# A change to a kernel

A Trainium2 kernel in raw Bass. Each change is traced through the code before it is run; then its result is given, and at the end why.

## The inputs

From the reference program:

~~~python
kernel_name = 'mk_decoder_postln_d1_seqx_r8_95b9ea'
~~~

The reference program's inputs, by name, type and shape:

~~~text
x: float32 [16, 56, 256]
ctx_2048: float32 [16, 1500, 256]
mask_BxS2_ik0: int32 [16, 1500]
L0_attn_Wq: float32 [256, 256]
L0_attn_bq: float32 [256]
L0_attn_Wk: float32 [256, 128]
L0_attn_bk: float32 [128]
L0_attn_Wv: float32 [256, 128]
L0_attn_bv: float32 [128]
L0_attn_Wo: float32 [256, 256]
L0_attn_bo: float32 [256]
L0_attn_Wr: float32 [256, 16]
L0_attn_br: float32 [16]
L0_xattn_Wq: float32 [256, 256]
L0_xattn_bq: float32 [256]
L0_xattn_Wk: float32 [256, 256]
L0_xattn_bk: float32 [256]
L0_xattn_Wv: float32 [256, 256]
L0_xattn_bv: float32 [256]
L0_xattn_Wo: float32 [256, 256]
L0_xattn_bo: float32 [256]
L0_xattn_ln_gamma: float32 [256]
L0_xattn_ln_beta: float32 [256]
L0_xattn_residual_scale: float32 []
L0_ffn_weight_up: float32 [1024, 256]
L0_ffn_weight_down: float32 [256, 1024]
L0_ffn_norm_weight: float32 [256]
L0_ffn_gamma: float32 [256]
~~~

## The kernel

This version passes the check below. Parts that the changes do not touch are left out, as marked.

~~~python
from contextlib import ExitStack
import numpy as np
import concourse.bass as bass
from concourse import mybir
F32 = mybir.dt.float32
F32R = mybir.dt.float32r
BF16 = mybir.dt.bfloat16
I32 = mybir.dt.int32
ALU = mybir.AluOpType
ACT = mybir.ActivationFunctionType
AX = mybir.AxisListType
B, SEQ, D = 16, 56, 256
CTX = 1500
NH, HD = 16, 16
NKV = 8
HID = 1024
TOPK = SEQ // 2
TILES = B // 2
SLOT = 64
KD = D // 128
CT = 125
NT = CTX // CT
NCH = 3
CH = CTX // NCH
TPC = NT // NCH
QUAD = 4 * SEQ
HQ = 2 * QUAD
SCALE = float(HD) ** -0.5
CLIP = 50.0
EXP_MAX = float(np.exp(np.float64(CLIP)))
EXP_MIN = float(np.exp(np.float64(-CLIP)))
NEG = -1e30
MAGIC = 1.5 * 2.0 ** 23
QB = 127.0
R_BQK, R_BO1, R_BO2, R_LNG, R_LNB, R_NW, R_FG = 0, 384, 640, 896, 1152, 1408, 1664
R_ALL = 1920
C_BV1, C_BQ2, C_BK2, C_BV2, C_BR, C_RS = 0, 2, 6, 8, 10, 11
C_ALL = 12
K_ID, K_D8, K_D4, K_DJ, K_DH, K_COS, K_SIN = 0, 128, 136, 140, 142, 158, 174
K_ALL = 190
LAG = 4
def spread(ap, axis, n):
    ap = ap.unsqueeze(axis)
    shape = list(ap.shape)
    shape[axis] = n
    return ap.to_broadcast(shape)
def build(nc, x, xT, ctxT, mask, w_qk, w_v, w_r, w_o, w_q2, w_k2, w_v2, w_o2, w_up, w_down,
          rows, cols, consts, out):
    with ExitStack() as ctx:
        def sb(name, shape, dt=F32):
            return ctx.enter_context(nc.sbuf_tensor(name, shape, dt))
        def sem(name):
            return ctx.enter_context(nc.semaphore(name))
        SC = ctx.enter_context(nc.psum_tensor("SC", [128, 2, 2, 512], F32))
        ACC = ctx.enter_context(nc.psum_tensor("ACC", [128, 2, 512], F32))
        W0 = ctx.enter_context(nc.psum_tensor("W0", [128, 512], F32))
        W1 = ctx.enter_context(nc.psum_tensor("W1", [128, 512], F32))
        W = [W0, W1]
        kc = sb("kc", [128, K_ALL])
        ident = kc[:, K_ID:K_ID + 128]
        d8 = kc[:, K_D8:K_D8 + 8]
        d4 = kc[:, K_D4:K_D4 + 4]
        dj = kc[:, K_DJ:K_DJ + 2]
        dh = kc[:, K_DH:K_DH + 16]
        rc = sb("rc", [128, R_ALL])
        cc = sb("cc", [128, C_ALL])
        ident_b = sb("ident_b", [128, 128], BF16)
        ones = sb("ones", [128, 64])
        ones_b = sb("ones_b", [64, 64], BF16)
        half = sb("half", [128, 1])
        mark = sb("mark", [1, 2])
        pbuf = sb("pbuf", [128, 4 * 2 * HQ])
        wqk, wv, wr, wo, wq2 = (
            pbuf[:, KD * o:KD * (o + n)].rearrange("p (k n) -> p k n", k=KD)
            for o, n in ((0, 384), (384, 128), (512, 32), (544, D), (800, 512)))
        wo2 = sb("wo2", [128, KD, D])
# ... lines 77 to 80 left out
        wup = sb("wup", [128, KD, HID], BF16)
        wdn = sb("wdn", [128, HID // 128, D], F32R)
        wsum = sb("wsum", [128, 2])
        wscale = sb("wscale", [128, 2])
        winv = sb("winv", [128, 2])
        sgam = sb("sgam", [128, D])
        nbr = sb("nbr", [128, 1])
        rs = sb("rs", [128, 1])
        mscale = sb("mscale", [CT, B * NT])
        mbias = sb("mbias", [CT, B * NT])
        x1_all = sb("x1_all", [128, TILES, D])
        q2_all = sb("q2_all", [128, TILES, 4, 128])
        oT_all = q2_all[:, :, 0:KD, :].rearrange("p t j n -> p j t n")
        craw = sb("craw", [128, 2, KD, CH])
        chi = sb("chi", [128, NCH, KD, CH], F32R)
        clo = sb("clo", [128, NCH, KD, CH], F32R)
        with ExitStack() as lent:
            early = lent.enter_context(nc.sbuf_tensor("early", [128, 2 * 4 * CTX], F32))
        kst = [sb(f"kst{i}", [128, 4, CTX], F32R) for i in range(2)]
# ... lines 100 to 110 left out
        def cut(n):
            i, o = at[0] // (NT * D), at[0] % (NT * D)
            if o + n > NT * D:
                i, o = i + 1, 0
            at[0] = i * NT * D + o + n
            return raw[i][:, o:o + n]
        early_at = [0]
        def cut_early(n):
            early_at[0] += n
            assert early_at[0] <= 8 * CTX
            return early[:, early_at[0] - n:early_at[0]]
        class Tile:
            pass
        T1 = [Tile(), Tile()]
# ... lines 125 to 150 left out
        T1[0].kbd, T1[0].pT, T1[0].vbd = kbd, pT, vbd
        T1[1].kbd = cut_early(2 * NKV * SEQ).rearrange("p (b n) -> p b n", b=2)
        T1[1].pT = cut_early(NKV * 128).rearrange("p (g n) -> p g n", g=NKV)
        T1[1].vbd = cut_early(2 * NKV * 32).rearrange("p (b g n) -> p b g n", b=2, g=NKV)
        for u in range(2):
            T1[u].negm = sb(f"negm{u}", [64, SEQ], BF16)
            T1[u].drop = cut_early(NH * SEQ // 2)[0:64, :].bitcast(BF16).rearrange("p (h k) -> p h k", h=NH)
        at[0] = 0
        oTb = cut(KD * 128).rearrange("p (j n) -> p j n", j=KD)
        x1c = cut(D)
        dl = cut(D)
        xb3 = cut(D)
        x2 = cut(D)
        xn = cut(D)
        xq = cut(D // 2).bitcast(BF16)
        xqT = cut(D // 2).bitcast(BF16).rearrange("p (j n) -> p j n", j=KD)
        z_half = cut(HID)
        th = cut(HID)
        y3 = cut(D)
        stats3 = cut(6)
        small = cut(16)
        hT_hi = kst[0][:, 0, 0:HID].rearrange("p (k n) -> p k n", k=8)
        hT_lo = kst[0][:, 1, 0:HID].rearrange("p (k n) -> p k n", k=8)
        up_raw, down_raw = (raw[i][:, 0:2 * HID] for i in range(2))
        wk_raw, wv_raw = (raw[0][:, 2 * HID + 512 * i:2 * HID + 512 * i + 512] for i in range(2))
        mski = kbd[0:CT, 0, 0:B * NT].bitcast(I32)
# ... lines 177 to 188 left out
        y_out = sem("y_out")
# ... lines 190 to 236 left out
        y1_rstd = sem("y1_rstd")
# ... lines 238 to 260 left out
        den_folded = sem("den_folded")
        rec_ready = sem("rec_ready")
        o2_ready = sem("o2_ready")
        o3_biased = sem("o3_biased")
        x1_copied = sem("x1_copied")
        d3_ready = sem("d3_ready")
        d3_steps = sem("d3_steps")
        v3_ready = sem("v3_ready")
        pow_done = sem("pow_done")
        xq_ready = sem("xq_ready")
        xqT_ready = sem("xqT_ready")
        xqT_copied = sem("xqT_copied")
        up_ready = sem("up_ready")
        z_ready = sem("z_ready")
        h_ready = sem("h_ready")
        hT_ready = sem("hT_ready")
        hThi_ready = sem("hThi_ready")
        hTlo_ready = sem("hTlo_ready")
        dn_ready = sem("dn_ready")
        y3_ready = sem("y3_ready")
        block = ctx.enter_context(nc.Block())
        @block.sync
        def _(sp):
            sp.dma_start(kc[:, :], consts).then_inc(const_in, 16)
            sp.dma_start(cc[:, :], cols).then_inc(const_in, 16)
            sp.dma_start(rc[:, :], rows.partition_broadcast(128)).then_inc(const_in, 16)
            sp.dma_start(wqk, w_qk.rearrange("(k p) n -> p k n", p=128)).then_inc(wself_in, 16)
            sp.dma_start(wv, w_v.rearrange("(k p) n -> p k n", p=128)).then_inc(wself_in, 16)
            sp.dma_start(wr, w_r.rearrange("(k p) n -> p k n", p=128)).then_inc(wself_in, 16)
            sp.dma_start(wo, w_o.rearrange("(k p) n -> p k n", p=128)).then_inc(wself_in, 16)
            sp.dma_start(wq2, w_q2.rearrange("(k p) n -> p k n", p=128)).then_inc(wself_in, 16)
            sp.dma_start(wo2[:, :, :], w_o2.rearrange("(k p) n -> p k n", p=128)).then_inc(wself_in, 16)
            sp.dma_start(mski, mask).then_inc(const_in, 16)
            sp.dma_start(wk_raw.rearrange("p (k n) -> p k n", k=KD),
                         w_k2.rearrange("(k p) n -> p k n", p=128)).then_inc(wk_in, 16)
            sp.dma_start(wv_raw.rearrange("p (k n) -> p k n", k=KD),
                         w_v2.rearrange("(k p) n -> p k n", p=128)).then_inc(wv_in, 16)
            sp.dma_start(up_raw.rearrange("p (k n) -> p k n", k=KD),
                         w_up.rearrange("(k p) n -> p k n", p=128)).then_inc(wup_in, 16)
            sp.dma_start(down_raw.rearrange("p (k n) -> p k n", k=HID // 128),
                         w_down.rearrange("(k p) n -> p k n", p=128)).then_inc(wdn_in, 16)
            def load_context(b, c, slot):
                sp.dma_start(craw[:, slot, :, :],
                             ctxT[bass.ds(b, 1), :, c * CH:(c + 1) * CH].rearrange(
                                 "o (k p) n -> p (o k) n", p=128)).then_inc(c_in[c], 16)
            for c in range(2):
                load_context(0, c, c)
            sp.wait_ge(wkv_split, 4)
            sp.wait_ge(wq_done, 2)
            for u in range(2):
                sp.dma_start(T1[u].xTt, xT[:, 128 * u:128 * u + 128].rearrange(
                    "(k p) n -> p k n", p=128)).then_inc(xT_in[u], 16)
                sp.dma_start(T1[u].xt, x[u, :, :]).then_inc(x_in[u], 16)
            with sp.Fori(1, TILES // 2) as r:
                for u in range(2):
                    sp.wait_ge(rv_ready, r * 2 + (u - 1))
                    sp.dma_start(T1[u].xTt, xT[:, bass.ds((r * 2 + u) * 128, 128)].rearrange(
                        "(k p) n -> p k n", p=128)).then_inc(xT_in[u], 16)
                for u in range(2):
                    sp.wait_ge(xb_ready, r * 2 + (u - 1))
                    sp.dma_start(T1[u].xt, x[bass.ds(r * 2 + u, 1), :, :].rearrange(
                        "o p n -> p (o n)")).then_inc(x_in[u], 16)
            def next_chunks(b, par, first=0):
                for c in range(first, NCH):
                    sp.wait_ge(clo_ready, b * NCH + (c - 1))
                    load_context(b, c, (par * NCH + c) % 2)
            next_chunks(0, 0, first=2)
            next_chunks(1, 1)
            with sp.Fori(1, TILES) as t:
                next_chunks(t * 2, 0)
                next_chunks(t * 2 + 1, 1)
            with sp.Fori(0, TILES) as t:
                sp.wait_ge(y3_ready, t + 1)
                for h in range(2):
                    sp.dma_start(out[bass.ds(t * 2 + h, 1), :, :].rearrange("o p n -> p (o n)"),
                                 y3[SLOT * h:SLOT * h + SEQ, :]).then_inc(y_out, 16)
            sp.wait_ge(y_out, 32 * TILES)
        @block.tensor
        def _(te):
            te.wait_ge(set_ones, 3)
            te.wait_ge(wq_abs, 2)
            te.matmul(W0[0:64, 0:2], ones[:, :], wsum[:, :], start=True, stop=True).then_inc(den_ready, 1)
            te.matmul(W0[64:128, 0:2], ones[:, :], wsum[:, :], start=True, stop=True).then_inc(wq_sum, 1)
            te.wait_ge(wq_mean, 1)
            def stage1(r, u, phase):
# ... lines 346 to 473 left out
            def weigh(n, par, i, prev=False):
                te.wait_ge(p2_clip, n * NT + (i + 1))
                te.wait_ge(v_ready, n * NT + (i + 1))
                if i == 0 and prev:
                    te.wait_ge(acc_read, n)
                for q in range(4):
                    mm = te.matmul(ACC[64 * (q % 2):64 * (q % 2) + 64, q // 2, 0:QUAD],
                                   v2[par][0:CT, i, 64 * q:64 * q + 64],
                                   p2[i % 3][:, QUAD * q:QUAD * q + QUAD],
                                   start=i == 0, stop=i == NT - 1)
                mm.then_inc(pv_done, 1)
            def denominators(n, project):
                te.wait_ge(p2_added, n * (NT - 1) + (NT - 1))
                if project:
                    te.wait_ge(v_ready, n * NT + (2 * NT + 1))
                for q in range(4):
                    mm = te.matmul(W0[64 * (q % 2):64 * (q % 2) + 64, QUAD * (q // 2):QUAD * (q // 2) + QUAD],
                                   ones[0:CT, :], psum2[:, QUAD * q:QUAD * q + QUAD], start=True, stop=True)
                mm.then_inc(den_ready, 1)
            def step(n, par, i, project, prev):
                scores(n, par, i, prev)
                if project:
                    kv_piece(n + 1, i, prev)
                if i >= 2:
                    weigh(n, par, i - 2, prev)
                elif prev:
                    weigh(n - 1, 1 - par, NT - 2 + i)
                if i == 2 and prev:
                    denominators(n - 1, project)
            def batch(n, par, project, project_next):
                for i in range(LAG, NT):
                    step(n, par, i, project, True)
                for i in range(LAG):
                    step(n + 1, 1 - par, i, project_next, True)
# ... lines 508 to 519 left out
            denominators(B - 1, False)
            te.wait_ge(o2_ready, B)
            te.wait_ge(wq_done, 2)
            with te.Fori(0, TILES) as t:
                te.wait_ge(o3_biased, t * 2 + 2)
                for k in range(KD):
                    mm = te.matmul(W0[:, 0:D], oTb[:, k, :], wo2[:, k, :], start=k == 0, stop=k == KD - 1)
                mm.then_inc(d3_ready, 1)
                te.wait_ge(xq_ready, t + 1)
                W1b = W1[:, 0:128].bitcast(BF16)
                for k in range(KD):
                    mm = te.transpose(W1b[:, 128 * k:128 * k + 128], xq[:, 128 * k:128 * k + 128], ident_b[:, :])
                mm.then_inc(xqT_ready, 1)
                te.wait_ge(xqT_copied, t + 1)
                for j in range(2):
                    for k in range(KD):
                        mm = te.matmul(SC[:, 0, j, :], xqT[:, k, :], wup[:, k, 512 * j:512 * j + 512],
                                       start=k == 0, stop=k == KD - 1)
                mm.then_inc(up_ready, 1)
                te.wait_ge(h_ready, t + 1)
                for k in range(8):
                    mm = te.transpose(SC[:, 1, k // 4, 128 * (k % 4):128 * (k % 4) + 128],
                                      th[:, 128 * k:128 * k + 128], ident)
                mm.then_inc(hT_ready, 1)
                te.wait_ge(hThi_ready, t + 1)
                for k in range(8):
                    te.matmul(ACC[:, 0, 0:D], hT_hi[:, k, :], wdn[:, k, :], start=k == 0, stop=False)
                te.wait_ge(hTlo_ready, t + 1)
                for k in range(8):
                    mm = te.matmul(ACC[:, 0, 0:D], hT_lo[:, k, :], wdn[:, k, :], start=False, stop=k == 7)
                mm.then_inc(dn_ready, 1)
        @block.scalar
        def _(se):
            def stage1(r, u, phase):
                t, m = r * 2 + u, T1[u]
                if phase == 0:
                    se.wait_ge(rv_ready, t + 1)
                    se.activation(m.er[0:64, :], m.W[1][0:64, 0:SLOT], ACT.Exp, bias=nbr[0:64, :], scale=-1.0)\
                      .then_inc(er_ready, 1)
                elif phase == 1:
                    se.wait_ge(qT_ready, t + 1)
                    se.copy(m.qT.rearrange("p j n -> p (j n)"), m.W[0][:, 0:256]).then_inc(qT_copied, 1)
                elif phase == 2:
                    se.wait_ge(s1_sub, t * 2 + 2)
                    se.activation(m.pe3, m.pe3, ACT.Exp, scale=SCALE).then_inc(p1_exp, 1)
                elif phase == 3:
                    se.wait_ge(pT_ready, t * 2 + 2)
                    se.copy(m.pT[:, 0:4, :].rearrange("p g n -> p (g n)"), m.W[0][:, :]).then_inc(pTa_copied, 1)
                elif phase == 4:
                    se.wait_ge(oT_ready, t + 1)
                    for j in range(2):
                        se.activation(m.oT[:, j, :], m.W[0][:, 128 * j:128 * j + 128], ACT.Identity,
                                      bias=cc[:, C_BV1 + j:C_BV1 + j + 1]).then_inc(oT_copied, 1)
                elif phase == 5:
                    se.wait_ge(x1T_ready, t + 1)
                    se.copy(m.x1T.rearrange("p j n -> p (j n)"), m.W[0][:, 0:256]).then_inc(x1T_copied, 1)
                elif phase == 6:
                    se.wait_ge(q2_ready, t + 1)
                    for q in range(4):
                        se.activation(q2_all[:, bass.ds(t, 1), q, :].rearrange("p o n -> p (o n)"),
                                      m.W[1][:, 128 * q:128 * q + 128], ACT.Identity,
                                      bias=cc[:, C_BQ2 + q:C_BQ2 + q + 1]).then_inc(q2_copied, 1)
# ... lines 582 to 601 left out
            def step(n, par, i, project, prev):
                se.wait_ge(s2_ready, n * NT + (i + 1))
                if i >= 3:
                    se.wait_ge(pv_done, n * NT + (i - 2))
                    se.wait_ge(p2_added, n * (NT - 1) + max(i - 3, 1))
                elif prev:
                    se.wait_ge(pv_done, n * NT + (i - 2))
                    se.wait_ge(p2_added, n * (NT - 1) + (i - 2))
                col = n * NT + i
                se.activation(p2[i % 3].rearrange("p (a n) -> p a n", a=2),
                              SC[0:CT, i % 2, :, 0:HQ], ACT.Exp,
                              bias=mbias[:, bass.ds(col, 1)], scale=mscale[:, bass.ds(col, 1)])\
                  .then_inc(p2_exp, 1)
                if project:
                    evacuate(n + 1, 1 - par, i, n * 9 + 9, n * 9 + 9)
            def batch(n, par, project, project_next):
                for i in range(LAG, NT):
                    step(n, par, i, project, True)
                for i in range(LAG):
                    step(n + 1, 1 - par, i, project_next, True)
# ... lines 622 to 630 left out
            for i in range(LAG, NT):
                step(B - 1, 1, i, False, True)
            se.wait_ge(o2_ready, B)
            with se.Fori(0, TILES) as t:
                for j in range(KD):
                    se.activation(oTb[:, j, :],
                                  oT_all[:, j, bass.ds(t, 1), :].rearrange("p o n -> p (o n)"), ACT.Identity,
                                  bias=cc[:, C_BV2 + j:C_BV2 + j + 1]).then_inc(o3_biased, 1)
                se.wait_ge(xqT_ready, t + 1)
                se.copy(xqT.rearrange("p j n -> p (j n)"), W1[:, 0:128].bitcast(BF16)).then_inc(xqT_copied, 1)
                se.wait_ge(up_ready, t + 1)
                se.activation(th.rearrange("p (a n) -> p a n", a=2), SC[:, 0, :, :], ACT.Tanh,
                              scale=small[:, 5:6]).then_inc(z_ready, 1)
                se.activation(z_half.rearrange("p (a n) -> p a n", a=2), SC[:, 0, :, :], ACT.Identity,
                              scale=small[:, 5:6]).then_inc(z_ready, 1)
                se.wait_ge(hT_ready, t + 1)
                se.copy(hT_hi.rearrange("p (a k) n -> p a (k n)", a=2), SC[:, 1, :, :]).then_inc(hThi_ready, 1)
                se.wait_ge(dn_ready, t + 1)
        @block.gpsimd
        def _(ge):
            ge.memset(ones[:, :], 1.0).then_inc(set_ones, 1)
            ge.memset(ones_b[:, :], 1.0).then_inc(set_ones, 1)
            ge.memset(half[:, :], -0.5).then_inc(set_ones, 1)
            ge.wait_ge(set_ones, 3)
            with ge.Fori(0, TILES // 2) as r:
                for u in range(2):
                    ge.wait_ge(negm_ready, r * 2 + (u + 1))
                    ge.tensor_tensor(T1[u].drop, spread(T1[u].negm[:, :], 1, NH),
                                     spread(dh[0:64, :], 2, SEQ), ALU.mult).then_inc(drop_ready, 1)
                for u in range(2):
                    ge.wait_ge(y1_veps, r * 2 + (u + 1))
                    ge.tensor_tensor(T1[u].rstd, T1[u].veps, half[:, :], ALU.pow).then_inc(y1_rstd, 1)
            def split_low(m, par, c):
                ge.wait_ge(chi_ready, m * NCH + (c + 1))
                ge.tensor_tensor(clo[:, c, :, :], craw[:, (par * NCH + c) % 2, :, :], chi[:, c, :, :].bitcast(F32), ALU.subtract)\
                  .then_inc(clo_ready, 1)
            def attend(n, par, prep0=True, prep1=True):
                for i in range(NT):
                    if i == 0 and prep0:
                        split_low(n + 1, 1 - par, 2)
                    if i == 4 and prep1:
                        split_low(n + 2, par, 0)
                    if i == 8 and prep1:
                        split_low(n + 2, par, 1)
                    if i >= 1:
                        ge.wait_ge(p2_clip, n * NT + (i + 1))
                        if i == 1:
                            ge.wait_ge(den_ready, n + 1)
                        if i >= 2:
                            ge.wait_ge(p2_added, n * (NT - 1) + (i - 1))
                        first = p2[0] if i == 1 else psum2
                        ge.tensor_tensor(psum2, first, p2[i % 3], ALU.add)\
                          .then_inc(p2_added, 1)
            for c in range(NCH):
                split_low(0, 0, c)
            split_low(1, 1, 0)
            split_low(1, 1, 1)
            with ge.Fori(0, TILES - 1) as t:
                attend(t * 2, 0)
                attend(t * 2 + 1, 1)
            attend(B - 2, 0, prep1=False)
            attend(B - 1, 1, prep0=False, prep1=False)
            with ge.Fori(0, TILES) as t:
                for s in range(4):
                    ge.wait_ge(v3_ready, t * 4 + (s + 1))
                    ge.tensor_tensor(small[:, 2:3], small[:, 1:2], half[:, :], ALU.pow).then_inc(pow_done, 1)
        @block.vector
        def _(ve):
            ve.wait_ge(const_in, 64)
            ve.tensor_copy(ident_b[:, :], ident)
            ve.memset(mark[:, :], 0.0)
            ve.tensor_scalar(nbr[:, :], cc[:, C_BR:C_BR + 1], -1.0, None, ALU.mult).then_inc(set_cols, 1)
            ve.tensor_scalar(rs[:, :], cc[:, C_RS:C_RS + 1], 0.0, 0.3, ALU.max, ALU.min).then_inc(set_cols, 1)
            ve.tensor_scalar(mbias[:, :], mski, 0.5, None, ALU.is_gt).then_inc(set_mask, 1)
            ve.wait_ge(set_mask, 1)
            ve.tensor_scalar(mscale[:, :], mbias[:, :], SCALE, None, ALU.mult)
            ve.tensor_scalar(mbias[:, :], mbias[:, :], CLIP, -CLIP, ALU.mult, ALU.add).then_inc(set_mask, 1)
            for hi, lo, r, arrived in ((wk_hi, wk_lo, wk_raw, wk_in), (wv_hi, wv_lo, wv_raw, wv_in)):
                ve.wait_ge(arrived, 16)
                r = r.rearrange("p (k n) -> p k n", k=KD)
                ve.tensor_copy(hi[:, :, :], r).then_inc(wkv_split, 1)
                ve.wait_ge(wkv_split, 1 if r is None else (1 if hi is wk_hi else 3))
                ve.tensor_tensor(lo[:, :, :], r, hi[:, :, :].bitcast(F32), ALU.subtract).then_inc(wkv_split, 1)
            for i, (r, arrived) in enumerate(((up_raw, wup_in), (down_raw, wdn_in))):
                ve.wait_ge(arrived, 16)
# ... lines 716 to 720 left out
            ve.wait_ge(wq_mean, 1)
            ve.reciprocal(winv[:, :], wscale[:, :]).then_inc(wq_inv, 1)
            ve.tensor_scalar(sgam[:, :], rc[:, R_FG:R_FG + D], wscale[:, 1:2], None, ALU.mult)
            ve.wait_ge(wq_inv, 1)
# ... lines 725 to 731 left out
            def wait_apart(semaphore, value):
                ve.wait_ge(semaphore, value)
                ve.tensor_copy(mark[:, 1:2], mark[:, 0:1])
# ... lines 735 to 825 left out
            def split_high(m, par, c):
                ve.wait_ge(c_in[c], m * 16 + 16)
                ve.tensor_copy(chi[:, c, :, :], craw[:, (par * NCH + c) % 2, :, :]).then_inc(chi_ready, 1)
# ... lines 829 to 856 left out
            def only_own(o, src):
                return ve.tensor_tensor(o.rearrange(h4, a=2, h=4), src, spread(spread(d4, 2, SEQ), 1, 2), ALU.mult)
            def fold(o, src):
                return ve.tensor_reduce(o.rearrange("p (a q) -> p a q", a=2),
                                        src.rearrange("p (a h q) -> p a q h", a=2, h=4), AX.X, ALU.add)
            def finish(n, t, b, part):
                if part == 0:
                    ve.wait_ge(pv_done, n * NT + NT)
                    only_own(accm, ACC[:, :, 0:QUAD].rearrange("p a (h q) -> p a h q", h=4)).then_inc(acc_read, 1)
                elif part == 1:
                    wait_apart(acc_read, n + 1)
                    fold(acc_own, accm).then_inc(acc_folded, 1)
                    ve.wait_ge(den_ready, n + 2)
                    only_own(denm, W0[:, 0:HQ].rearrange(h4, a=2, h=4)).then_inc(den_read, 1)
                    wait_apart(den_read, n + 1)
                    fold(den_own, denm).then_inc(den_folded, 1)
                elif part == 2:
                    ve.wait_ge(den_folded, n + 1)
                    ve.reciprocal(rec_own, den_own).then_inc(rec_ready, 1)
                else:
                    ve.wait_ge(acc_folded, n + 1)
                    ve.wait_ge(rec_ready, n + 1)
                    ve.tensor_tensor(oT_all[:, :, bass.ds(t, 1), SLOT * b:SLOT * b + SEQ].rearrange(
                                         "p a o q -> p (a o) q"),
                                     acc_own.rearrange("p (a q) -> p a q", a=2),
                                     rec_own.rearrange("p (a q) -> p a q", a=2), ALU.mult)\
                      .then_inc(o2_ready, 1)
            def step(n, t, b, i, next0, next1, prev=None):
                ve.wait_ge(p2_exp, n * NT + (i + 1))
                ve.tensor_scalar(p2[i % 3], p2[i % 3], EXP_MAX, EXP_MIN, ALU.min, ALU.max)\
                  .then_inc(p2_clip, 1)
                if i == 0 and next0:
                    split_high(n + 1, 1 - b, 2)
                if i == 4 and next1:
                    split_high(n + 2, b, 0)
                if i == 8 and next1:
                    split_high(n + 2, b, 1)
                if next0:
                    if 5 <= i < 9:
                        queries(n + 1, t if b == 0 else t + 1, 1 - b, 1 - b, i - 5)
                    keys_low(n + 1, 1 - b, i)
                if prev is not None:
                    for part in {1: (0,), 2: (1,), 3: (2, 3)}.get(i, ()):
                        finish(n - 1, *prev, part)
            def batch(n, t, b, next0, next1, next2):
                t1, b1 = (t, 1) if b == 0 else (t + 1, 0)
                for i in range(LAG, NT):
                    step(n, t, b, i, next0, next1)
                for i in range(LAG):
                    step(n + 1, t1, b1, i, next1, next2, prev=(t, b))
# ... lines 907 to 923 left out
            for part in range(4):
                finish(B - 1, TILES - 1, 1, part)
            K3 = 20
            def stage3(t):
                done = [0]
                def then(ins):
                    done[0] += 1
                    ins.then_inc(d3_steps, 1)
                    wait_apart(d3_steps, t * K3 + done[0])
                def layer_norm(o, v, s):
                    then(ve.bn_stats(stats3, v))
                    then(ve.bn_aggr(small[:, 6:8], stats3))
                    ve.tensor_scalar(small[:, 1:2], small[:, 7:8], 1e-5, None, ALU.add).then_inc(v3_ready, 1)
                    ve.wait_ge(pow_done, t * 4 + (s + 1))
                    return ve.tensor_scalar(o, v, small[:, 6:7], small[:, 2:3], ALU.subtract, ALU.mult)
                ve.tensor_tensor(xb3, x1_all[:, bass.ds(t, 1), :].rearrange("p o n -> p (o n)"),
                                 rc[:, R_LNB:R_LNB + D], ALU.add)
                ve.wait_ge(d3_ready, t + 1)
                then(ve.tensor_tensor(dl, W0[:, 0:D], rc[:, R_BO2:R_BO2 + D], ALU.add))
                then(ve.tensor_scalar(dl, dl, rs[:, :], None, ALU.mult))
                then(layer_norm(dl, dl, 0))
                then(ve.tensor_tensor(dl, dl, rc[:, R_LNG:R_LNG + D], ALU.mult))
                then(ve.tensor_tensor(x2, dl, xb3, ALU.add))
                then(layer_norm(x2, x2, 1))
                then(ve.tensor_tensor_reduce(xn, x2, x2, 1.0, 0.0, ALU.mult, ALU.add, small[:, 0:1]))
                ve.tensor_scalar(small[:, 1:2], small[:, 0:1], 1.0 / D, 1e-6, ALU.mult, ALU.add)\
                  .then_inc(v3_ready, 1)
                ve.wait_ge(pow_done, t * 4 + 3)
                then(ve.scalar_tensor_tensor(xn, x2, small[:, 2:3], rc[:, R_NW:R_NW + D], ALU.mult, ALU.mult))
                then(ve.tensor_reduce(small[:, 3:4], xn, AX.X, ALU.max, apply_absolute_value=True))
                then(ve.tensor_scalar(small[:, 3:4], small[:, 3:4], 1e-8, None, ALU.max))
                then(ve.reciprocal(small[:, 4:5], small[:, 3:4]))
                then(ve.tensor_scalar(xn, xn, QB, small[:, 4:5], ALU.mult, ALU.mult))
                ve.tensor_scalar(small[:, 5:6], small[:, 3:4], 0.5 / QB, wscale[:, 0:1], ALU.mult, ALU.mult)
                ve.tensor_scalar(xq, xn, MAGIC, -MAGIC, ALU.add, ALU.add).then_inc(xq_ready, 1)
                ve.wait_ge(z_ready, t * 2 + 2)
                ve.scalar_tensor_tensor(th, th, 1.0, z_half, ALU.add, ALU.mult).then_inc(h_ready, 1)
                ve.wait_ge(hThi_ready, t + 1)
                ve.tensor_tensor(hT_lo.rearrange("p (a k) n -> p a (k n)", a=2), SC[:, 1, :, :],
                                 hT_hi.bitcast(F32).rearrange("p (a k) n -> p a (k n)", a=2),
                                 ALU.subtract).then_inc(hTlo_ready, 1)
                ve.wait_ge(dn_ready, t + 1)
                then(ve.tensor_tensor(xb3, ACC[:, 0, 0:D], sgam[:, :], ALU.mult))
                then(ve.scalar_tensor_tensor(x2, x2, 2.0, xb3, ALU.mult, ALU.add))
                layer_norm(y3, x2, 3).then_inc(y3_ready, 1)
                assert done[0] == K3, done[0]
                ve.wait_ge(y_out, t * 32 + 32)
            with ve.Fori(0, TILES) as t:
                stage3(t)
def kernel(**inputs):
    import concourse.bacc as bacc
    from concourse.bass_utils import run_bass_kernel_spmd
    a = {k: np.asarray(v) for k, v in inputs.items()}
    def padded(rows):
        o = np.zeros((B, SLOT, rows.shape[-1]), np.float32)
        o[:, :SEQ] = rows
        return o.reshape(TILES, 2 * SLOT, rows.shape[-1])
# ... lines 981 to 1007 left out
    for b in range(2):
        r = slice(SLOT * b, SLOT * b + SEQ)
        consts[r, K_COS:K_COS + HD] = np.tile(np.cos(freqs), 2)
# ... lines 1011 to 1032 left out
    for name, v in arrays.items():
        v = np.ascontiguousarray(v)
        feeds[f"in_{name}"] = v
        args.append(nc.dram_tensor(f"in_{name}", v.shape, mybir.dt.from_np(v.dtype), kind="ExternalInput").ap())
    out = nc.dram_tensor("out", (B, SEQ, D), F32, kind="ExternalOutput").ap()
# ... lines 1038 to 1041 left out
~~~

## The check

Each version is built for the chip and then run in the instruction-level simulator with its race detector on. The run must end, and the outputs must be finite and agree with the reference within bounds. A version can fail by a data race, a semaphore race, a deadlock, NaN or inf, wrong values, a read of memory that it has not written, or a refusal by the build. The simulator fills memory that was never written with NaN and refuses most reads of bytes that still belong to an earlier tile.

## Change 1, to the kernel above

~~~diff
--- before.py
+++ after.py
@@ -16,6 +16,8 @@
 HID = 1024
 TOPK = SEQ // 2
 TILES = B // 2
+G3 = 4
+GROUPS = TILES // G3
 SLOT = 64
 KD = D // 128
 CT = 125
@@ -67,7 +69,7 @@
         ident_b = sb("ident_b", [128, 128], BF16)
         ones = sb("ones", [128, 64])
         ones_b = sb("ones_b", [64, 64], BF16)
-        half = sb("half", [128, 1])
+        half = sb("half", [128, G3])
         mark = sb("mark", [1, 2])
         pbuf = sb("pbuf", [128, 4 * 2 * HQ])
         wqk, wv, wr, wo, wq2 = (
@@ -156,21 +158,19 @@
             T1[u].negm = sb(f"negm{u}", [64, SEQ], BF16)
             T1[u].drop = cut_early(NH * SEQ // 2)[0:64, :].bitcast(BF16).rearrange("p (h k) -> p h k", h=NH)
         at[0] = 0
-        oTb = cut(KD * 128).rearrange("p (j n) -> p j n", j=KD)
-        x1c = cut(D)
-        dl = cut(D)
-        xb3 = cut(D)
-        x2 = cut(D)
-        xn = cut(D)
-        xq = cut(D // 2).bitcast(BF16)
-        xqT = cut(D // 2).bitcast(BF16).rearrange("p (j n) -> p j n", j=KD)
-        z_half = cut(HID)
-        th = cut(HID)
-        y3 = cut(D)
-        stats3 = cut(6)
-        small = cut(16)
-        hT_hi = kst[0][:, 0, 0:HID].rearrange("p (k n) -> p k n", k=8)
-        hT_lo = kst[0][:, 1, 0:HID].rearrange("p (k n) -> p k n", k=8)
+        early_at[0] = 0
+        wide = G3 * D
+        oTb = cut_early(KD * G3 * 128).rearrange("p (j n) -> p j n", j=KD)
+        xb3, dl, x2, xn = (cut_early(wide).rearrange("p (i n) -> p i n", i=G3) for _ in range(4))
+        xq = cut_early(wide // 2).bitcast(BF16).rearrange("p (i n) -> p i n", i=G3)
+        xqT = cut_early(wide // 2).bitcast(BF16).rearrange("p (i j n) -> p i j n", i=G3, j=KD)
+        th = [cut_early(HID) for _ in range(G3)]
+        stats3 = cut(6 * G3).rearrange("p (i n) -> p i n", i=G3)
+        mv3 = cut(2 * G3).rearrange("p (i n) -> p i n", i=G3)
+        ssq3, eps3, rstd3, amax3, rmax3, s5 = (cut(G3) for _ in range(6))
+        bo2rs = cut(D)
+        hT = [[c[:, :, :, :].rearrange("p c k n -> p (c k n)")[:, HID * i:HID * i + HID].rearrange(
+            "p (k n) -> p k n", k=8) for c in (chi, clo)] for i in range(2)]
         up_raw, down_raw = (raw[i][:, 0:2 * HID] for i in range(2))
         wk_raw, wv_raw = (raw[0][:, 2 * HID + 512 * i:2 * HID + 512 * i + 512] for i in range(2))
         mski = kbd[0:CT, 0, 0:B * NT].bitcast(I32)
@@ -262,7 +262,6 @@
         rec_ready = sem("rec_ready")
         o2_ready = sem("o2_ready")
         o3_biased = sem("o3_biased")
-        x1_copied = sem("x1_copied")
         d3_ready = sem("d3_ready")
         d3_steps = sem("d3_steps")
         v3_ready = sem("v3_ready")
@@ -277,6 +276,7 @@
         hThi_ready = sem("hThi_ready")
         hTlo_ready = sem("hTlo_ready")
         dn_ready = sem("dn_ready")
+        dn_read = sem("dn_read")
         y3_ready = sem("y3_ready")
         block = ctx.enter_context(nc.Block())
         @block.sync
@@ -329,12 +329,13 @@
             with sp.Fori(1, TILES) as t:
                 next_chunks(t * 2, 0)
                 next_chunks(t * 2 + 1, 1)
-            with sp.Fori(0, TILES) as t:
-                sp.wait_ge(y3_ready, t + 1)
+            with sp.Fori(0, GROUPS) as g:
+                sp.wait_ge(y3_ready, g + 1)
                 for h in range(2):
-                    sp.dma_start(out[bass.ds(t * 2 + h, 1), :, :].rearrange("o p n -> p (o n)"),
-                                 y3[SLOT * h:SLOT * h + SEQ, :]).then_inc(y_out, 16)
-            sp.wait_ge(y_out, 32 * TILES)
+                    sp.dma_start(out[bass.ds(g * (2 * G3), 2 * G3), :, :].rearrange(
+                                     "(i h) p n -> h p i n", h=2)[h],
+                                 x1_all[SLOT * h:SLOT * h + SEQ, bass.ds(g * G3, G3), :]).then_inc(y_out, 16)
+            sp.wait_ge(y_out, 32 * GROUPS)
         @block.tensor
         def _(te):
             te.wait_ge(set_ones, 3)
@@ -520,34 +521,57 @@
             denominators(B - 1, False)
             te.wait_ge(o2_ready, B)
             te.wait_ge(wq_done, 2)
-            with te.Fori(0, TILES) as t:
-                te.wait_ge(o3_biased, t * 2 + 2)
-                for k in range(KD):
-                    mm = te.matmul(W0[:, 0:D], oTb[:, k, :], wo2[:, k, :], start=k == 0, stop=k == KD - 1)
-                mm.then_inc(d3_ready, 1)
-                te.wait_ge(xq_ready, t + 1)
-                W1b = W1[:, 0:128].bitcast(BF16)
-                for k in range(KD):
-                    mm = te.transpose(W1b[:, 128 * k:128 * k + 128], xq[:, 128 * k:128 * k + 128], ident_b[:, :])
-                mm.then_inc(xqT_ready, 1)
-                te.wait_ge(xqT_copied, t + 1)
+            def up(g, i):
+                te.wait_ge(xqT_copied, g * 2 + (i // 2 + 1))
+                if i >= 2:
+                    te.wait_ge(h_ready, g * G3 + (i - 1))
                 for j in range(2):
                     for k in range(KD):
-                        mm = te.matmul(SC[:, 0, j, :], xqT[:, k, :], wup[:, k, 512 * j:512 * j + 512],
+                        mm = te.matmul(SC[:, i % 2, j, :], xqT[:, i, k, :], wup[:, k, 512 * j:512 * j + 512],
                                        start=k == 0, stop=k == KD - 1)
                 mm.then_inc(up_ready, 1)
-                te.wait_ge(h_ready, t + 1)
-                for k in range(8):
-                    mm = te.transpose(SC[:, 1, k // 4, 128 * (k % 4):128 * (k % 4) + 128],
-                                      th[:, 128 * k:128 * k + 128], ident)
-                mm.then_inc(hT_ready, 1)
-                te.wait_ge(hThi_ready, t + 1)
-                for k in range(8):
-                    te.matmul(ACC[:, 0, 0:D], hT_hi[:, k, :], wdn[:, k, :], start=k == 0, stop=False)
-                te.wait_ge(hTlo_ready, t + 1)
-                for k in range(8):
-                    mm = te.matmul(ACC[:, 0, 0:D], hT_lo[:, k, :], wdn[:, k, :], start=False, stop=k == 7)
+            def turn(g, i):
+                te.wait_ge(h_ready, g * G3 + (i + 1))
+                for hh in range(2):
+                    if i >= 1:
+                        te.wait_ge(hTlo_ready, g * (2 * G3) + (2 * i + hh - 1))
+                    for k in range(4):
+                        mm = te.transpose(ACC[:, hh, 128 * k:128 * k + 128],
+                                          th[i][:, 512 * hh + 128 * k:512 * hh + 128 * k + 128], ident)
+                    mm.then_inc(hT_ready, 1)
+            def down(g, i):
+                if i >= 2:
+                    te.wait_ge(dn_read, g * G3 + (i - 1))
+                for part, ready in ((0, hThi_ready), (1, hTlo_ready)):
+                    for hh in range(2):
+                        te.wait_ge(ready, g * (2 * G3) + (2 * i + hh + 1))
+                        for k in range(4 * hh, 4 * hh + 4):
+                            mm = te.matmul(W0[:, D * (i % 2):D * (i % 2) + D], hT[i % 2][part][:, k, :],
+                                           wdn[:, k, :], start=part == 0 and k == 0, stop=part == 1 and k == 7)
                 mm.then_inc(dn_ready, 1)
+            with te.Fori(0, GROUPS) as g:
+                te.wait_ge(o3_biased, g * 2 + 2)
+                for i in range(G3):
+                    for k in range(KD):
+                        mm = te.matmul(SC[:, 0, i // 2, D * (i % 2):D * (i % 2) + D],
+                                       oTb[:, k, 128 * i:128 * i + 128], wo2[:, k, :],
+                                       start=k == 0, stop=k == KD - 1)
+                mm.then_inc(d3_ready, 1)
+                W1b = W1[:, :].bitcast(BF16)
+                for pair in range(2):
+                    te.wait_ge(xq_ready, g * 2 + (pair + 1))
+                    for i in (2 * pair, 2 * pair + 1):
+                        for k in range(KD):
+                            o = 128 * (KD * i + k)
+                            mm = te.transpose(W1b[:, o:o + 128], xq[:, i, 128 * k:128 * k + 128], ident_b[:, :])
+                    mm.then_inc(xqT_ready, 1)
+                for i in range(G3 + 2):
+                    if i < G3:
+                        up(g, i)
+                    if 1 <= i <= G3:
+                        turn(g, i - 1)
+                    if i >= 2:
+                        down(g, i - 2)
         @block.scalar
         def _(se):
             def stage1(r, u, phase):
@@ -631,21 +655,28 @@
             for i in range(LAG, NT):
                 step(B - 1, 1, i, False, True)
             se.wait_ge(o2_ready, B)
-            with se.Fori(0, TILES) as t:
+            with se.Fori(0, GROUPS) as g:
                 for j in range(KD):
-                    se.activation(oTb[:, j, :],
-                                  oT_all[:, j, bass.ds(t, 1), :].rearrange("p o n -> p (o n)"), ACT.Identity,
+                    se.activation(oTb[:, j, :].rearrange("p (t n) -> p t n", t=G3),
+                                  oT_all[:, j, bass.ds(g * G3, G3), :], ACT.Identity,
                                   bias=cc[:, C_BV2 + j:C_BV2 + j + 1]).then_inc(o3_biased, 1)
-                se.wait_ge(xqT_ready, t + 1)
-                se.copy(xqT.rearrange("p j n -> p (j n)"), W1[:, 0:128].bitcast(BF16)).then_inc(xqT_copied, 1)
-                se.wait_ge(up_ready, t + 1)
-                se.activation(th.rearrange("p (a n) -> p a n", a=2), SC[:, 0, :, :], ACT.Tanh,
-                              scale=small[:, 5:6]).then_inc(z_ready, 1)
-                se.activation(z_half.rearrange("p (a n) -> p a n", a=2), SC[:, 0, :, :], ACT.Identity,
-                              scale=small[:, 5:6]).then_inc(z_ready, 1)
-                se.wait_ge(hT_ready, t + 1)
-                se.copy(hT_hi.rearrange("p (a k) n -> p a (k n)", a=2), SC[:, 1, :, :]).then_inc(hThi_ready, 1)
-                se.wait_ge(dn_ready, t + 1)
+                W1b = W1[:, :].bitcast(BF16)
+                for pair in range(2):
+                    se.wait_ge(xqT_ready, g * 2 + (pair + 1))
+                    se.copy(xqT[:, 2 * pair:2 * pair + 2, :, :].rearrange("p i j n -> p (i j n)"),
+                            W1b[:, 512 * pair:512 * pair + 512]).then_inc(xqT_copied, 1)
+                for i in range(G3 + 1):
+                    if i < G3:
+                        se.wait_ge(up_ready, g * G3 + (i + 1))
+                        se.activation(th[i].rearrange("p (a n) -> p a n", a=2), SC[:, i % 2, :, :], ACT.Tanh,
+                                      scale=s5[:, i:i + 1]).then_inc(z_ready, 1)
+                    if i >= 1:
+                        if i >= 3:
+                            se.wait_ge(dn_ready, g * G3 + (i - 2))
+                        for hh in range(2):
+                            se.wait_ge(hT_ready, g * (2 * G3) + (2 * (i - 1) + hh + 1))
+                            se.copy(hT[(i - 1) % 2][0][:, 4 * hh:4 * hh + 4, :].rearrange("p k n -> p (k n)"),
+                                    ACC[:, hh, :]).then_inc(hThi_ready, 1)
         @block.gpsimd
         def _(ge):
             ge.memset(ones[:, :], 1.0).then_inc(set_ones, 1)
@@ -659,7 +690,7 @@
                                      spread(dh[0:64, :], 2, SEQ), ALU.mult).then_inc(drop_ready, 1)
                 for u in range(2):
                     ge.wait_ge(y1_veps, r * 2 + (u + 1))
-                    ge.tensor_tensor(T1[u].rstd, T1[u].veps, half[:, :], ALU.pow).then_inc(y1_rstd, 1)
+                    ge.tensor_tensor(T1[u].rstd, T1[u].veps, half[:, 0:1], ALU.pow).then_inc(y1_rstd, 1)
             def split_low(m, par, c):
                 ge.wait_ge(chi_ready, m * NCH + (c + 1))
                 ge.tensor_tensor(clo[:, c, :, :], craw[:, (par * NCH + c) % 2, :, :], chi[:, c, :, :].bitcast(F32), ALU.subtract)\
@@ -690,10 +721,10 @@
                 attend(t * 2 + 1, 1)
             attend(B - 2, 0, prep1=False)
             attend(B - 1, 1, prep0=False, prep1=False)
-            with ge.Fori(0, TILES) as t:
+            with ge.Fori(0, GROUPS) as g:
                 for s in range(4):
-                    ge.wait_ge(v3_ready, t * 4 + (s + 1))
-                    ge.tensor_tensor(small[:, 2:3], small[:, 1:2], half[:, :], ALU.pow).then_inc(pow_done, 1)
+                    ge.wait_ge(v3_ready, g * 4 + (s + 1))
+                    ge.tensor_tensor(rstd3, eps3, half[:, :], ALU.pow).then_inc(pow_done, 1)
         @block.vector
         def _(ve):
             ve.wait_ge(const_in, 64)
@@ -924,52 +955,102 @@
             for part in range(4):
                 finish(B - 1, TILES - 1, 1, part)
             K3 = 20
-            def stage3(t):
+            ve.tensor_scalar(bo2rs, rc[:, R_BO2:R_BO2 + D], rs[:, :], None, ALU.mult)
+            def stage3(g):
                 done = [0]
-                def then(ins):
+                tiles = range(G3)
+                def then(ins, apart=False):
                     done[0] += 1
                     ins.then_inc(d3_steps, 1)
-                    wait_apart(d3_steps, t * K3 + done[0])
-                def layer_norm(o, v, s):
-                    then(ve.bn_stats(stats3, v))
-                    then(ve.bn_aggr(small[:, 6:8], stats3))
-                    ve.tensor_scalar(small[:, 1:2], small[:, 7:8], 1e-5, None, ALU.add).then_inc(v3_ready, 1)
-                    ve.wait_ge(pow_done, t * 4 + (s + 1))
-                    return ve.tensor_scalar(o, v, small[:, 6:7], small[:, 2:3], ALU.subtract, ALU.mult)
-                ve.tensor_tensor(xb3, x1_all[:, bass.ds(t, 1), :].rearrange("p o n -> p (o n)"),
-                                 rc[:, R_LNB:R_LNB + D], ALU.add)
-                ve.wait_ge(d3_ready, t + 1)
-                then(ve.tensor_tensor(dl, W0[:, 0:D], rc[:, R_BO2:R_BO2 + D], ALU.add))
-                then(ve.tensor_scalar(dl, dl, rs[:, :], None, ALU.mult))
-                then(layer_norm(dl, dl, 0))
-                then(ve.tensor_tensor(dl, dl, rc[:, R_LNG:R_LNG + D], ALU.mult))
-                then(ve.tensor_tensor(x2, dl, xb3, ALU.add))
-                then(layer_norm(x2, x2, 1))
-                then(ve.tensor_tensor_reduce(xn, x2, x2, 1.0, 0.0, ALU.mult, ALU.add, small[:, 0:1]))
-                ve.tensor_scalar(small[:, 1:2], small[:, 0:1], 1.0 / D, 1e-6, ALU.mult, ALU.add)\
-                  .then_inc(v3_ready, 1)
-                ve.wait_ge(pow_done, t * 4 + 3)
-                then(ve.scalar_tensor_tensor(xn, x2, small[:, 2:3], rc[:, R_NW:R_NW + D], ALU.mult, ALU.mult))
-                then(ve.tensor_reduce(small[:, 3:4], xn, AX.X, ALU.max, apply_absolute_value=True))
-                then(ve.tensor_scalar(small[:, 3:4], small[:, 3:4], 1e-8, None, ALU.max))
-                then(ve.reciprocal(small[:, 4:5], small[:, 3:4]))
-                then(ve.tensor_scalar(xn, xn, QB, small[:, 4:5], ALU.mult, ALU.mult))
-                ve.tensor_scalar(small[:, 5:6], small[:, 3:4], 0.5 / QB, wscale[:, 0:1], ALU.mult, ALU.mult)
-                ve.tensor_scalar(xq, xn, MAGIC, -MAGIC, ALU.add, ALU.add).then_inc(xq_ready, 1)
-                ve.wait_ge(z_ready, t * 2 + 2)
-                ve.scalar_tensor_tensor(th, th, 1.0, z_half, ALU.add, ALU.mult).then_inc(h_ready, 1)
-                ve.wait_ge(hThi_ready, t + 1)
-                ve.tensor_tensor(hT_lo.rearrange("p (a k) n -> p a (k n)", a=2), SC[:, 1, :, :],
-                                 hT_hi.bitcast(F32).rearrange("p (a k) n -> p a (k n)", a=2),
-                                 ALU.subtract).then_inc(hTlo_ready, 1)
-                ve.wait_ge(dn_ready, t + 1)
-                then(ve.tensor_tensor(xb3, ACC[:, 0, 0:D], sgam[:, :], ALU.mult))
-                then(ve.scalar_tensor_tensor(x2, x2, 2.0, xb3, ALU.mult, ALU.add))
-                layer_norm(y3, x2, 3).then_inc(y3_ready, 1)
+                    (wait_apart if apart else ve.wait_ge)(d3_steps, g * K3 + done[0])
+                def moments(v, s, with_stats=True):
+                    if with_stats:
+                        for i in tiles:
+                            last = ve.bn_stats(stats3[:, i, :], v[:, i, :])
+                        then(last, apart=True)
+                    for i in tiles:
+                        last = ve.bn_aggr(mv3[:, i, :], stats3[:, i, :])
+                    then(last)
+                    ve.tensor_scalar(eps3, mv3[:, :, 1], 1e-5, None, ALU.add).then_inc(v3_ready, 1)
+                def row(name):
+                    return rc[:, name:name + D]
+                ve.tensor_tensor(xb3, x1_all[:, bass.ds(g * G3, G3), :], spread(row(R_LNB), 1, G3), ALU.add)
+                ve.wait_ge(d3_ready, g + 1)
+                then(ve.scalar_tensor_tensor(
+                    dl, SC[:, 0, :, :].rearrange("p a (i n) -> p (a i) n", i=2), rs[:, :],
+                    spread(bo2rs, 1, G3), ALU.mult, ALU.add), apart=True)
+                moments(dl, 0)
+                for i in tiles:
+                    last = ve.scalar_tensor_tensor(dl[:, i, :], dl[:, i, :], mv3[:, i, 0:1], row(R_LNG),
+                                                   ALU.subtract, ALU.mult)
+                then(last)
+                ve.wait_ge(pow_done, g * 4 + 1)
+                for i in tiles:
+                    last = ve.scalar_tensor_tensor(x2[:, i, :], dl[:, i, :], rstd3[:, i:i + 1], xb3[:, i, :],
+                                                   ALU.mult, ALU.add)
+                then(last, apart=True)
+                moments(x2, 1)
+                ve.wait_ge(pow_done, g * 4 + 2)
+                for i in tiles:
+                    last = ve.tensor_scalar(x2[:, i, :], x2[:, i, :], mv3[:, i, 0:1], rstd3[:, i:i + 1],
+                                            ALU.subtract, ALU.mult)
+                then(last, apart=True)
+                for i in tiles:
+                    last = ve.tensor_tensor_reduce(xn[:, i, :], x2[:, i, :], x2[:, i, :], 1.0, 0.0,
+                                                   ALU.mult, ALU.add, ssq3[:, i:i + 1])
+                then(last)
+                ve.tensor_scalar(eps3, ssq3, 1.0 / D, 1e-6, ALU.mult, ALU.add).then_inc(v3_ready, 1)
+                ve.wait_ge(pow_done, g * 4 + 3)
+                for i in tiles:
+                    last = ve.scalar_tensor_tensor(xn[:, i, :], x2[:, i, :], rstd3[:, i:i + 1], row(R_NW),
+                                                   ALU.mult, ALU.mult)
+                then(last, apart=True)
+                then(ve.tensor_reduce(amax3, xn, AX.X, ALU.max, apply_absolute_value=True))
+                then(ve.tensor_scalar(amax3, amax3, 1e-8, None, ALU.max))
+                then(ve.reciprocal(rmax3, amax3))
+                for i in tiles:
+                    last = ve.tensor_scalar(xn[:, i, :], xn[:, i, :], QB, rmax3[:, i:i + 1], ALU.mult, ALU.mult)
+                then(last)
+                ve.tensor_scalar(s5, amax3, 0.5 / QB, wscale[:, 0:1], ALU.mult, ALU.mult)
+                for pair in range(2):
+                    ve.tensor_scalar(xq[:, 2 * pair:2 * pair + 2, :], xn[:, 2 * pair:2 * pair + 2, :],
+                                     MAGIC, -MAGIC, ALU.add, ALU.add).then_inc(xq_ready, 1)
+                for i in range(G3 + 2):
+                    if i < G3:
+                        ve.wait_ge(z_ready, g * G3 + (i + 1))
+                        ve.scalar_tensor_tensor(th[i].rearrange("p (a n) -> p a n", a=2),
+                                                th[i].rearrange("p (a n) -> p a n", a=2), 1.0,
+                                                SC[:, i % 2, :, :], ALU.add, ALU.mult).then_inc(h_ready, 1)
+                    if 1 <= i <= G3:
+                        hi, lo = hT[(i - 1) % 2]
+                        if i >= 3:
+                            ve.wait_ge(dn_ready, g * G3 + (i - 2))
+                        for hh in range(2):
+                            ks = slice(4 * hh, 4 * hh + 4)
+                            ve.wait_ge(hThi_ready, g * (2 * G3) + (2 * (i - 1) + hh + 1))
+                            ve.tensor_tensor(lo[:, ks, :].rearrange("p k n -> p (k n)"), ACC[:, hh, :],
+                                             hi[:, ks, :].bitcast(F32).rearrange("p k n -> p (k n)"),
+                                             ALU.subtract).then_inc(hTlo_ready, 1)
+                    if i >= 2:
+                        j = i - 2
+                        ve.wait_ge(dn_ready, g * G3 + (j + 1))
+                        ve.scalar_tensor_tensor(xb3[:, j, :], W0[:, D * (j % 2):D * (j % 2) + D], s5[:, j:j + 1],
+                                                sgam[:, :], ALU.mult, ALU.mult).then_inc(dn_read, 1)
+                        ve.wait_ge(dn_read, g * G3 + (j + 1))
+                        then(ve.scalar_tensor_tensor(x2[:, j, :], x2[:, j, :], 2.0, xb3[:, j, :],
+                                                     ALU.mult, ALU.add), apart=True)
+                        last = ve.bn_stats(stats3[:, j, :], x2[:, j, :])
+                then(last, apart=True)
+                moments(x2, 3, with_stats=False)
+                wait_apart(pow_done, g * 4 + 4)
+                for i in tiles:
+                    last = ve.tensor_scalar(x1_all[:, bass.ds(g * G3 + i, 1), :].rearrange("p o n -> p (o n)"),
+                                            x2[:, i, :], mv3[:, i, 0:1], rstd3[:, i:i + 1],
+                                            ALU.subtract, ALU.mult)
+                last.then_inc(y3_ready, 1)
                 assert done[0] == K3, done[0]
-                ve.wait_ge(y_out, t * 32 + 32)
-            with ve.Fori(0, TILES) as t:
-                stage3(t)
+            with ve.Fori(0, GROUPS) as g:
+                stage3(g)
 def kernel(**inputs):
     import concourse.bacc as bacc
     from concourse.bass_utils import run_bass_kernel_spmd
~~~

### Trace

1. The diff in order.
- Constants: `G3 = 4`, `GROUPS = 2`; `half` grows to [128, 4].
- Stage-3 buffers: `oTb`, `xb3`, `dl`, `x2`, `xn`, `xq`, `xqT`, `th` move to `early`. Small statistics and `bo2rs` stay in `raw`. `hT` moves to `chi`/`clo`.
- Semaphores: `x1_copied` goes, `dn_read` comes.
- Sync: one pair of stores per group, read from `x1_all`.
- Tensor: `up`, `turn`, `down` use SC[:, i%2], ACC[:, hh] and halves of W0; transposes go to halves of W1.
- Scalar: grouped bias, two W1 copies, tanh, high copies.
- GpSimd: `half[:, 0:1]` in stage 1, 4-wide pow in stage 3.
- Vector: `bo2rs`, grouped `stage3`, and no `y_out` wait.

2. Space. The `early` cuts are oTb 1024, four of 1024 (4096), xq 512, xqT 512 and th 4096, which total 10240 words against the asserted 12000. `hT` needs 2 x 1024 words of the 3000 in each of `chi` and `clo`. The `raw` cuts are 24 + 8 + 24 + 256 = 312. All fit.

3. Are the borrowed bytes free? `early` shares bytes with `kst`. Scalar waits `o2_ready` at B before writing `oTb`. The vector queue first passes `finish(B - 1, ...)`, which waits for the last `pv_done` and `den_ready`. The last scores precede these on the tensor queue, and matmuls complete in program order. `chi`/`clo` belong to projections issued earlier still. The bodies of `scores` and `kv_piece` are left out, but their calls precede the last `weigh`. `bo2rs` is read only after the `xb3` add and the `d3_ready` wait.

4. Does the step count match `K3 = 20`? dl 1, moments 2 (3), dl 4, x2 5, moments 2 (7), x2 8, ssq 9, xn 10, amax 11 and 12, rmax 13, xn 14, four updates 18, stats 19, aggregation 20. The assert holds.

5. Arithmetic. `(d3 + bo2) * rs` becomes `d3 * rs + bo2rs`. LNG is applied before rstd, which commutes. `z_half` carried `s5`; now h is (tanh + 1) * raw z and `s5` multiplies W0 afterwards. `s5` is one value per token partition, so it passes through the down product. Values agree.

6. pow handshakes. v3_ready reaches g*4+1..4 and pow_done the same. `eps3` is rewritten only after the previous pow_done wait. `rstd3` is rewritten only after the vector engine has moved past its readers and incremented v3_ready. In group 1, the first v3_ready follows several vector self-waits, so the last reads of group 0 are finished.

7. Deadlock, group 0.
- Tensor i=0: up(0). i=1: up(1), turn(0) needs h 1. i=2: up(2) needs h 1; turn(1) needs h 2 and hTlo 1, 2; down(0) needs hi and lo 1, 2. i=3: up(3) needs h 2; turn(2) needs h 3 and hTlo 3, 4; down(1) needs hi and lo 3, 4. i=4: turn(3) needs h 4 and hTlo 5, 6; down(2) needs dn_read 1 and hi and lo 5, 6. i=5: down(3) needs dn_read 2 and hi and lo 7, 8.
- Vector gives h 1; then h 2, lo 1, 2; then h 3, lo 3, 4, dn_read 1; then h 4, lo 5, 6, dn_read 2.
- Scalar's `dn_ready` waits are 1 at i=3 and 2 at i=4, both supplied by downs that tensor reaches. No cycle. Group 1 adds 4 or 8 to each count.

8. Buffer reuse. hT slot 0 is rewritten for tile 2 after dn_ready 1. SC[:, 0] is rewritten by up(2) after h 1, which follows the tanh and the vector read. ACC[:, hh] is rewritten by turn(i) after hTlo 2i+hh-1, the last reader of that bank. While vector reads ACC[:, 0], scalar may read ACC[:, 1], a different bank. These close.

9. Stores. Each `out` view is [56, 4, 256], matching `x1_all[64h:64h+56, 4 tiles, :]`. y3_ready comes on the last of four in-order vector writes. Group 1 writes other tiles, so losing the per-iteration `y_out` wait is harmless; the final wait of 64 equals all increments.

10. W0: may tensor write one half while vector reads the other? `W0[:, D * (i % 2):D * (i % 2) + D]` is two 1 KiB halves of one 2 KiB bank, on all 128 partitions. The guard is `if i >= 2: te.wait_ge(dn_read, ...)`, so down(1) has none. Vector reads half 0 into `xb3[:, 0, :]` after dn_ready 1. On the tensor queue down(0) is followed by up(3), turn(2) and down(1). Their waits are h 2, h 3, hTlo 3, 4 and hThi 3, 4, and vector issues every one of those increments before the W0 read of tile 0. Nothing makes down(1) wait for that read. Likewise down(2) waits dn_read 1, but tile 1's read gives dn_read 2. The bytes differ, the bank and quadrants are the same.

11. W1: same question. `W1[:, :].bitcast(BF16)` is 1024 elements, one bank. Pair 0 fills elements 0-511 and raises xqT_ready; scalar then copies them. Tensor waits only `xq_ready` 2, which vector gives right after xq_ready 1, and transposes pair 1 into elements 512-1023. No wait on xqT_copied 1 stands before it. Scalar's read of the bank and tensor's write are unordered and close in time. The old code filled W1 once per tile, and its next write came after the copy.

12. How serious is that? The Trainium skill's PSUM page says a TensorE write with a ScalarE or VectorE read in one bank and quadrant collides even at disjoint columns, with an error and wrong reads; guarding should be by bank. Columns in separate halves are therefore no protection.

13. start flags in shared banks. In the d3 product, i=0 finishes both k before i=1 clears the bits of SC[:, 0, 0]. down(i) finishes all 16 matmuls before down(i+1) starts. Only bits are cleared, so finished sums stay.

14. Operands. Each vector instruction has at most one PSUM tensor, GpSimd touches only SBUF, PSUM writes come only from tensor, and `SC[:, 0]` merges to a uniform 256-word step. These are legal.

15. Weighing. Values, counts, space and progress hold. The remaining fault is the pair of unordered accesses to one bank: W1 between the pair transposes and the scalar copy, met first, then W0 between down(1) and the vector read. If only overlapping bytes were compared, the version would pass; judged by bank it fails as a PSUM bank conflict. The forecast is a race of that kind.

Verdict before the run: it fails with a data race (chance of passing: 38 in 100).

### Result

The version failed with a data race.

~~~text
RaceCondition: Single-core race (core 0)
READ(v2_0) without proper synchronization with prior op WRITE(v2_0) which is DVE instruction #1011, but this READ is only synchronized with DVE instructions through #1010.
Prior Instruction I-3924 : DVE TensorScalarPtr out=[dt.float32@v2_0_set+56:[[3072, 128], [1, 256]]] in=[dt.float32@rc_set+640:[[1920, 128], [1, 256]], dt.float32@rs_set:[[1, 128], [1, 1]]] op0=AluOpType.mult reverse0=False op1=AluOpType.bypass reverse1=False apply_transpose=False is_tensor_scalar_addr=False is_scalar_tensor_tensor=False is_tensor_tensor_scan=False negate_second_output=False 
Current Instruction I-3942 : DVE TensorScalarPtr wait:S[d3_ready]>=R[DVE_tmp_3939] out=[dt.float32@early_set+2048:[[12000, 128], [1, 1024]]] in=[dt.float32@SC_set:[[2048, 128], [1, 1024]], dt.float32@rs_set:[[1, 128], [1, 1]], dt.float32@v2_0_set+56:[[3072, 128], [0, 4], [1, 256]]] op0=AluOpType.mult reverse0=False op1=AluOpType.add reverse1=False apply_transpose=False is_tensor_scalar_addr=False is_scalar_tensor_tensor=True is_tensor_tensor_scan=False negate_second_output=False  update:S[d3_steps]++1
~~~

## Trying a fix

The message names a read of `v2_0` on the vector engine that is ordered only after vector instruction #1010, while the bytes come from #1011. #1011 is the added `ve.tensor_scalar(bo2rs, ...)`, writing 256 words at offset 56, which is where the cuts 24 + 8 + 24 place `bo2rs`. The reader is the first `scalar_tensor_tensor` into `dl`. Its `d3_ready` wait counts a tensor increment, and neither the `bo2rs` write nor the `xb3` add increments anything, so program order alone separates write and read. Step 3 relied on that. A repair can attach an increment to the write and wait for it before the read. One wait before the loop serves both groups; counting it in `d3_steps` would shift every `g * K3` target. The other printed stage-3 writes are covered by later counted steps or handshakes.

~~~diff
--- before.py
+++ after.py
@@ -278,4 +278,5 @@
         dn_ready = sem("dn_ready")
         dn_read = sem("dn_read")
+        bo2_scaled = sem("bo2_scaled")
         y3_ready = sem("y3_ready")
         block = ctx.enter_context(nc.Block())
@@ -956,5 +957,6 @@
                 finish(B - 1, TILES - 1, 1, part)
             K3 = 20
-            ve.tensor_scalar(bo2rs, rc[:, R_BO2:R_BO2 + D], rs[:, :], None, ALU.mult)
+            ve.tensor_scalar(bo2rs, rc[:, R_BO2:R_BO2 + D], rs[:, :], None, ALU.mult).then_inc(bo2_scaled, 1)
+            ve.wait_ge(bo2_scaled, 1)
             def stage3(g):
                 done = [0]
~~~

The increment comes on completion of the write, so the wait orders both groups' reads after it, and no other engine is held. The cost is one more semaphore; the number allocated in left-out lines is unknown but was met before with the same total. The greater risk is a fault hidden so far: the shared banks of W1 and W0 from steps 10 and 11, if the detector compares banks. The bytes there are disjoint, so passing is more likely. Chance of passing: 80 in 100.

The patched version failed with a data race.

~~~text
PsumBankConflict: PSUM bank conflict (core 0): Activation READ(W1) and the earlier PE WRITE(W1) both use PSUM bank 7, partitions 0-31, and nothing orders them: the earlier instruction is PE instruction #4602 and engine Activation is only synchronized with PE instructions through #4598. Two engines may not access one 2048-byte PSUM bank within the same 32-partition quadrant at the same time, reads included and whether or not their bytes overlap (here partitions 0-127 on PE and 0-127 on Activation): the bank is one single-ported RAM per partition and the hardware does not arbitrate. On trn2 the NEFF runs to completion and NRT reports TRAINIUM_NC_ERROR_TYPE_PSUM_COLLISION (NRT_EXEC_COMPLETED_WITH_ERR, code 1004), a colliding read can return corrupted data and a colliding Activation or DVE write is mostly dropped; measured for every pairing of a PE write, an Activation read or write and a DVE read or write in one block, clean across quadrants and across banks. Order the two with a semaphore wait, or put them on different banks. (neuron-cc's scheduler fences such pairs, in a pass concours
~~~

### A second try, on top of the first

The `bo2rs` race is gone; a fault that it hid now shows. Step 11 found it: the Activation read of W1, bank 7, is the pair-0 copy, ordered through PE #4598, and #4602 fits the last of the four pair-1 transposes, which wait only for `xq_ready`. The message is cut at its end. The repair makes pair 1 wait for the first `xqT_copied` of the group. Step 10's slip in W0 is mended too: down(1) writes one half of the bank while the vector engine may read the other, and down(2), down(3) lag their readers by one count in the same way. Giving odd tiles bank W1 makes the printed `dn_read` guard right and keeps two products in flight. W1 is free by then, since up(2) has already waited for both copies.

~~~diff
--- before.py
+++ after.py
@@ -548,5 +548,5 @@
                         te.wait_ge(ready, g * (2 * G3) + (2 * i + hh + 1))
                         for k in range(4 * hh, 4 * hh + 4):
-                            mm = te.matmul(W0[:, D * (i % 2):D * (i % 2) + D], hT[i % 2][part][:, k, :],
+                            mm = te.matmul(W[i % 2][:, 0:D], hT[i % 2][part][:, k, :],
                                            wdn[:, k, :], start=part == 0 and k == 0, stop=part == 1 and k == 7)
                 mm.then_inc(dn_ready, 1)
@@ -562,4 +562,6 @@
                 for pair in range(2):
                     te.wait_ge(xq_ready, g * 2 + (pair + 1))
+                    if pair == 1:
+                        te.wait_ge(xqT_copied, g * 2 + 1)
                     for i in (2 * pair, 2 * pair + 1):
                         for k in range(KD):
@@ -1037,5 +1039,5 @@
                         j = i - 2
                         ve.wait_ge(dn_ready, g * G3 + (j + 1))
-                        ve.scalar_tensor_tensor(xb3[:, j, :], W0[:, D * (j % 2):D * (j % 2) + D], s5[:, j:j + 1],
+                        ve.scalar_tensor_tensor(xb3[:, j, :], W[j % 2][:, 0:D], s5[:, j:j + 1],
                                                 sgam[:, :], ALU.mult, ALU.mult).then_inc(dn_read, 1)
                         ve.wait_ge(dn_read, g * G3 + (j + 1))
~~~

Scalar's first copy needs only the first `xqT_ready`, so the new wait adds no cycle. Each down bank now alternates: tile i follows the read of tile i - 2. The next group's W1 transposes wait for `xq_ready`, which the vector engine raises after its last read of W1. SC is guarded by `h_ready` and ACC by `hTlo_ready`, bank by bank. What remains is a hidden value or bank fault resting on left-out lines, which seems less likely than a pass. Chance of passing: 86 in 100.

The patched version passed the check.

The run confirms both patches together, though not on a chip. The patch cures the `bo2rs` fault for the check and orders the W1 pair. The W0 edit was never tested alone. Pair 1's transposes no longer overlap the pair-0 copy; writing them to W0, idle then, would keep that. The first forecast's "the same total" is false: the patch allocates one more semaphore than before. Its expectation that disjoint bytes would pass was refuted.

## Why change 1 failed

The check requires a read to be synchronised with the prior write, even on one engine. The earlier kernel had no `bo2rs`: it added `rc` directly and passed `dl` on through `then(...)`. On the chip, the Trainium skill's VectorE page says that DRAIN does not make a same-engine read-after-write safe, but that one intervening DVE op removed the measured stale reads; the `xb3` add is such an op.

The second message states its own rule: two engines' accesses to one bank and quadrant need an order, whatever their bytes. Before the change, W1 was filled and copied once per tile, and W0 received one product at a time.

On a chip. Only the checker objects to the `bo2rs` pair; by the code and the pages no harm to the result on a chip follows from it (not run).

The trace in hindsight. The forecast of a data race came true first by another cause than the trace gave. Step 3 met the pair and closed it on "read only after the `xb3` add and the `d3_ready` wait"; neither follows the write's completion. Step 15's "The remaining fault is the pair of unordered accesses to one bank" is false, since the `bo2rs` read was also unordered. Its "If only overlapping bytes were compared, the version would pass" is false too: that write and read overlap. Step 10's claim that vector "issues every one of those increments" is false for hThi 3, 4, which scalar increments; its missing order still stands.

The second run bore out step 11. No run reported the W0 sharing of step 10; the patched version removes it, and only the code supports that finding.

To carry over. When a change hoists a constant into a new Vector instruction, check that the first Vector read comes after an explicit drain or after a wait on a semaphore that this very write, or a later Vector compute instruction, increments. A wait on another engine's semaphore covers the write only if its chain starts at the write or after it. After one fault is mended, judge the trace's other findings again: one message does not clear them.
